# A change to a kernel

A Trainium2 kernel in Tile. Each change is traced through the code before it is run; then its result is given, and at the end why.

## The inputs

From the reference program:

~~~python
kernel_name = 'mk_gnn_resnorm_d1_gnn_r8_5393a1'
~~~

The reference program's inputs, by name, type and shape:

~~~text
x: float32 [6250, 128]
src: int32 [206250]
dst: int32 [206250]
edge_attr_32: float32 [206250, 32]
edge_attr_32_n2: float32 [206250, 32]
edge_weight: float32 [206250]
L0_gnn_rad_W1: float32 [32, 128]
L0_gnn_rad_b1: float32 [128]
L0_gnn_rad_W2: float32 [128, 128]
L0_gnn_rad_b2: float32 [128]
L0_gnn_sph_W1: float32 [32, 128]
L0_gnn_sph_b1: float32 [128]
L0_gnn_sph_W2: float32 [128, 128]
L0_gnn_sph_b2: float32 [128]
L0_gnn_Wq: float32 [128, 128]
L0_gnn_Wk: float32 [128, 128]
L0_gnn_Wv: float32 [128, 128]
~~~

## The kernel

This version passes the check below.

~~~python
import math
from contextlib import ExitStack
import numpy as np
import concourse.bass as bass
import concourse.tile as tile
from concourse import mybir
from concourse.bass import ds
from concourse.masks import make_identity
from concourse._compat import with_exitstack
F32 = mybir.dt.float32
BF16 = mybir.dt.bfloat16
U8 = mybir.dt.uint8
I32 = mybir.dt.int32
AF = mybir.ActivationFunctionType
OP = mybir.AluOpType
AX = mybir.AxisListType
PSUM = bass.MemoryType.PSUM
DRAM = bass.MemoryType.DRAM
SP = mybir.EngineType.SP
WAIT = mybir.DependencyInfo(mybir.DependencyClass.Sync, mybir.DependencyReason.DATA)
P = 128
N = 6250
D = 128
HEADS = 8
HD = D // HEADS
R = 32
E = 206250
GT = 16
QT = 4
NQ = GT // QT
NG = math.ceil(E / (P * GT))
NT = NG * GT
EG = P * GT
EQ = P * QT
QUADS = math.ceil(E / EQ)
NB = math.ceil(N / P)
NBC = 7
ROWS = (NB + 1) * P
W = 32
LB = 4
XQ = 10
RING = 16
CHECK = 20
XL = 3
NEIGHBORS = 16.0
EPS = 1e-5
SCALE = 1.0 / (math.sqrt(HD) * NEIGHBORS)
@with_exitstack
def gnn_kernel(ctx, tc, x, src, dst, weight, edges, rad_W1, rad_b1, rad_W2, rad_b2,
               sph_W1, sph_b1, sph_W2, sph_b2, Wq, Wk, Wv, out):
    nc = tc.nc
    const = ctx.enter_context(tc.tile_pool(name="const", bufs=1))
    dram = ctx.enter_context(tc.tile_pool(name="dram", bufs=1, space=DRAM))
    kv_tab = dram.tile([NB * P, 2 * D], F32, name="kv_tab")
    rel_lin = dram.tile([NT, P], BF16, name="rel_lin")
    acc = dram.tile([ROWS, D], F32, name="acc")
    wkv = const.tile([P, 2 * D], F32, name="wkv")
    wq = const.tile([P, D], F32, name="wq")
    dst_i = const.tile([P, NT], I32, name="dst_i")
    src_i = const.tile([P, NT], I32, name="src_i")
    src_x = const.tile([P, math.ceil(XQ / NQ) * GT], I32, name="src_x")
    scale = const.tile([P, NT], F32, name="scale")
    w1 = const.tile([P, D], F32, name="w1")
    w2 = const.tile([P, 2, D], F32, name="w2")
    b1 = const.tile([P, 2], F32, name="b1")
    b2 = const.tile([P, 2], F32, name="b2")
    bsum = const.tile([P, 1], F32, name="bsum")
    brow = const.tile([3, QT, D], BF16, name="brow")
    onesb = const.tile([3, P], BF16, name="onesb")
    ident = const.tile([P, P], F32, name="ident")
    col = const.tile([P, P], F32, name="col")
    row = const.tile([P, 1], F32, name="row")
    roww = const.tile([P, 1], F32, name="roww")
    ones = const.tile([P, P], F32, name="ones")
    eps = const.tile([P, 1], F32, name="eps")
    rel = const.tile([P, NT], F32, name="rel")
    gb_i = const.tile([1, NG], I32, name="gb_i")
    off = const.tile([P, NG, NQ], F32, name="off")
    rowq = const.tile([P, NG], F32, name="rowq")
    rowp = const.tile([P, NG], F32, name="rowp")
    gb = const.tile([P, NG], F32, name="gb")
    step = const.tile([P, NG - 1], F32, name="step")
    ends = const.tile([P, 8], F32, name="ends")
    general = const.tile([1, 1], I32, name="general")
    gp = ctx.enter_context(tc.tile_pool(name="group", bufs=2))
    ep = ctx.enter_context(tc.tile_pool(name="edge", bufs=2))
    aux = ctx.enter_context(tc.tile_pool(name="aux", bufs=1, space=PSUM))
    side = aux.tile([P, QT * P], F32, name="side")
    colp, rowwp = side[:, :P], side[:, P:P + 1]
    alphas = side[:, 2 * P:2 * P + QT * HEADS].rearrange("p (t h) -> p t h", h=HEADS)
    def quad_of(name, bufs, width=D):
        return ep.tile([P, QT, width], F32, name=name, bufs=bufs)
    def gather(o, table, index):
        return nc.gpsimd.indirect_dma_start(
            out=o, out_offset=None, in_=table,
            in_offset=bass.IndirectOffsetOnAxis(ap=index, axis=0))
    order = [g * NQ + j for g in range(NG) for j in (0, 2, 1, 3) if g * NQ + j < QUADS]
    r_of = {}
    feats_of, relb_of, act_of, kv_of, hot_of, hotT_of, x_of, q_of, msg_of = ({} for _ in range(9))
    po_of, part_of, to_of, tot_of, xT_of, y0_of, kq_of, pick_of, pq_of, pw_of = ({} for _ in range(10))
    def gathers(q, marks=()):
        kv = quad_of("kv", RING, 2 * D)
        for t in range(QT):
            o = gather(kv[:, t, :], kv_tab, src_i[:, q * QT + t:q * QT + t + 1])
            if marks:
                tc.add_manual_dep(o.ins, marks[t].ins.name, WAIT, reason="no gather ahead of TensorE")
        kv_of[q] = kv
    def load_feats(g, mark=None):
        feats_of[g] = gp.tile([P, EG // 2], F32, name="feats")
        o = nc.sync.dma_start(feats_of[g], edges[g])
        if mark is not None:
            tc.add_manual_dep(o.ins, mark.ins.name, WAIT, reason="one signal of TensorE a quad")
    def quads_in(g):
        return min(NQ, QUADS - g * NQ)
    def load_rel(g):
        relb_of[g] = gp.tile([P, EQ], BF16, name="relb")
        r = rel_lin[g * GT:(g + 1) * GT, :].rearrange("(j t) e -> j (t e)", j=NQ)
        nc.sync.dma_start(relb_of[g], r[:, None, :].to_broadcast([NQ, W, EQ]))
    def rows_from(table, at):
        return table.bitcast(U8).rearrange("n b -> (n b)")[ds(at, P * D * 4)].rearrange(
            "(p b) -> p b", p=P)
    def load_x(g, mark=None):
        r_of[g] = nc.values_load(gb_i[:1, g:g + 1], engines=(SP,), min_val=0, max_val=(N - P) * D * 4,
                                 skip_runtime_bounds_check_because="the table is clamped to it")
        x_of[g] = gp.tile([P, D], F32, name="x", bufs=XL + 4)
        o = nc.sync.dma_start(x_of[g].bitcast(U8), rows_from(x, r_of[g]))
        if mark is not None:
            tc.add_manual_dep(o.ins, mark.ins.name, WAIT, reason="one signal of TensorE a quad")
    manual = ctx.enter_context(ExitStack())
    manual.enter_context(tc.manual_schedule())
    nc.sync.dma_start(src_x, src[:, :math.ceil(XQ / NQ) * GT])
    nc.scalar.dma_start(wkv[:, :D], Wk)
    nc.scalar.dma_start(wkv[:, D:], Wv)
    nc.scalar.dma_start(wq, Wq)
    make_identity(nc, ident)
    nc.gpsimd.iota(col, pattern=[[1, P]], base=0, channel_multiplier=0,
                   allow_small_or_imprecise_dtypes=True)
    nc.gpsimd.iota(row, pattern=[[1, 1]], base=0, channel_multiplier=1,
                   allow_small_or_imprecise_dtypes=True)
    nc.vector.memset(ones, 1.0)
    nc.vector.memset(eps, EPS)
    nc.vector.memset(ends, 0.0)
    nc.vector.memset(onesb, 1.0)
    with tc.tile_pool(name="nodes", bufs=1) as nodes, \
            tc.tile_pool(name="nodes_ps", bufs=2, space=PSUM) as nps:
        chunks = [(c, min(QT, NB - c)) for c in range(0, NB, QT)]
        quads_x = order[:XQ]
        xs_of = {}
        smalls = []
        for i, (w, b, bb) in enumerate(((rad_W2, rad_b1, rad_b2), (sph_W2, sph_b1, sph_b2))):
            smalls += [(w2[:, i, :], w), (b1[:, i:i + 1], b[:, None]), (b2[:, i:i + 1], bb[:, None])]
        for i, w in enumerate((rad_W1, sph_W1, rad_W1, sph_W1)):
            smalls.append((w1[i * R:(i + 1) * R, :], w))
        def load_nodes(k):
            c, n = chunks[k]
            xs = ep.tile([P, EQ], F32, name="act", bufs=8).rearrange("p (t d) -> p t d", d=D)
            xs_of[k] = xs
            full = min(n, N // P - c)
            if full > 0:
                nc.sync.dma_start(xs[:, :full, :],
                                  x[c * P:(c + full) * P, :].rearrange("(p n) d -> p n d", p=P))
            if full < n:
                nc.vector.memset(xs[:, full, :], 0.0)
                nc.sync.dma_start(xs[:N - (c + full) * P, full, :], x[(c + full) * P:, :])
        def gather_x(q):
            xs_of[q, "x"] = xs = quad_of("msg", XQ)
            for t in range(QT):
                gather(xs[:, t, :], x, src_x[:, q * QT + t:q * QT + t + 1])
        def turn(k, n):
            pt = nps.tile([P, QT, P], F32, name="pt", bufs=3)
            for i in range(n):
                nc.tensor.transpose(pt[:, i, :], xs_of[k][:, i, :], ident)
            xT_of[k] = nodes.tile([P, QT, P], F32, name="xT", bufs=4)
            nc.scalar.activation(xT_of[k][:, :n, :], pt[:, :n, :], AF.Copy)
        def k_and_v(k, n):
            kvs = quad_of("kv", RING, 2 * D)
            for h in range(0, n, 2):
                m = min(2, n - h)
                pk = nps.tile([P, 2, 2 * D], F32, name="pk", bufs=3)
                for i in range(m):
                    nc.tensor.matmul(pk[:, i, :], xT_of[k][:, h + i, :], wkv, start=True, stop=True)
                nc.vector.tensor_copy(kvs[:, h:h + m, :], pk[:, :m, :])
            return kvs
        def store(k, kvs):
            c, n = chunks[k]
            nc.sync.dma_start(kv_tab[c * P:(c + n) * P, :].rearrange("(p n) d -> p n d", p=P),
                              kvs[:, :n, :])
        qb = nodes.tile([P, NG, NQ], F32, name="qb")
        relT = nodes.tile([P, math.ceil(NT / P), P], BF16, name="relT")
        df = nodes.tile([1, NG * NQ], F32, name="df")
        b_in = nodes.tile([3, 2, D], F32, name="b_in")
        b_left = nodes.tile([3, D], F32, name="b_left")
        b_part = nodes.tile([3, D], BF16, name="b_part")
        b_all = nodes.tile([3, D], F32, name="b_all")
        b_row = nodes.tile([3, 3], F32, name="b_row")
        for i, b in enumerate((rad_b2, sph_b2)):
            smalls.append((b_in[:, i, :], b[None, :].to_broadcast([3, D])))
        def bias_rows():
            nc.vector.tensor_tensor(b_left, b_in[:, 0, :], b_in[:, 1, :], op=OP.add)
            for i in range(3):
                nc.vector.tensor_copy(b_part, b_left)
                nc.vector.tensor_scalar(b_row[:, i:i + 1], row[:3], float(i), None, op0=OP.is_equal)
                if i == 0:
                    nc.vector.tensor_scalar(b_all, b_part, b_row[:, 0:1], None, op0=OP.mult)
                else:
                    nc.vector.scalar_tensor_tensor(b_all, b_part, b_row[:, i:i + 1], b_all,
                                                   op0=OP.mult, op1=OP.add)
                if i < 2:
                    nc.vector.tensor_tensor(b_left, b_left, b_part, op=OP.subtract)
            nc.vector.tensor_copy(brow, b_all[:, None, :].to_broadcast([3, QT, D]))
        def firsts():
            nc.vector.tensor_copy(df, dst_i[:1, ::QT])
        def starts():
            pq = nps.tile([P, NG * NQ], F32, name="pb", bufs=1)
            nc.tensor.matmul(pq, ones[:1, :], df, start=True, stop=True)
            nc.vector.tensor_scalar(qb.rearrange("p g j -> p (g j)"), pq, float(N - W), 0.0,
                                    op0=OP.min, op1=OP.max)
        def receivers(part):
            g = slice(part * NG // 4, (part + 1) * NG // 4)
            t = slice(g.start * GT, g.stop * GT)
            relv = rel[:, t].rearrange("p (g j t) -> p g j t", j=NQ, t=QT)
            nc.vector.tensor_copy(rel[:, t], dst_i[:, t])
            nc.vector.tensor_tensor(
                relv, relv, qb[:, g, :, None].to_broadcast([P, g.stop - g.start, NQ, QT]),
                op=OP.subtract)
        def tables():
            nc.vector.tensor_scalar(gb, qb[:, :, 0], float(N - P), None, op0=OP.min)
            nc.vector.tensor_scalar(gb_i, gb[:1], float(D * 4), None, op0=OP.mult)
            load_x(0)
            for j in range(NQ):
                b = slice(j * W, (j + 1) * W)
                nc.vector.tensor_scalar(roww[b, :], row[b, :], float(j * W), None, op0=OP.subtract)
                nc.vector.tensor_tensor(rowq[b], qb[b, :, j], gb[b], op=OP.subtract)
            nc.vector.tensor_scalar(rowq, rowq, roww, None, op0=OP.add)
            nc.vector.tensor_tensor(off, gb[:, :, None].to_broadcast([P, NG, NQ]), qb, op=OP.subtract)
            nc.vector.tensor_scalar(off, off, row, None, op0=OP.add)
            nc.vector.tensor_copy(rowwp, roww)
            nc.vector.tensor_copy(colp, col)
        def steps():
            nc.vector.tensor_tensor(step, gb[:, 1:], gb[:, :NG - 1], op=OP.subtract)
            nc.vector.tensor_scalar(rowp[:, 1:], step, -1.0, row, op0=OP.mult, op1=OP.add)
            nc.vector.memset(rowp[:, :1], -1.0)
        def turn_rel(t):
            n = min(P, NT - t)
            pt = nps.tile([P, QT, P], F32, name="pt", bufs=3)
            nc.tensor.transpose(pt[:n, 0, :], rel[:, t:t + n], ident)
            nc.scalar.activation(relT[:n, t // P, :], pt[:n, 0, :], AF.Copy)
        def store_rel(a, b):
            for i, n in ((slice(a, min(b, NT // P)), P), (slice(NT // P, b), NT % P)):
                if i.start < i.stop:
                    t = slice(i.start * P, i.start * P + (i.stop - i.start) * n)
                    nc.sync.dma_start(rel_lin[t, :].rearrange("(n p) e -> p n e", p=n), relT[:n, i, :])
        def first_rel():
            turn_rel(0)
            store_rel(0, 1)
            load_rel(0)
        AHEAD = RING - 2
        beside = {3: [firsts], 4: [starts], 5: [lambda: receivers(0)], 6: [tables],
                  7: [first_rel], 10: [lambda: load_feats(0)], 11: [steps]}
        for part in range(1, 4):
            beside.setdefault(7 + part, []).append(lambda part=part: receivers(part))
        for q in quads_x:
            gather_x(q)
        warm = nps.tile([P, NG * NQ], F32, name="pb", bufs=1)
        for _ in range(12):
            nc.tensor.transpose(warm[:, :P], ident, ident)
        for k in range(8):
            load_nodes(k)
            if k == 5:
                nc.sync.dma_start(dst_i, dst)
        work = [(k, n) for k, (c, n) in enumerate(chunks)] + [((q, "x"), QT) for q in quads_x]
        turn(*work[0])
        turn(*work[1])
        for i, (k, n) in enumerate(work):
            if i + 2 < len(work):
                turn(*work[i + 2])
            kvs = k_and_v(k, n)
            for o, w in smalls[i:i + 1]:
                nc.scalar.dma_start(o, w)
            if i >= len(chunks):
                kv_of[k[0]] = kvs
                continue
            store(k, kvs)
            if k + 8 < len(chunks):
                load_nodes(k + 8)
            if k == 4:
                nc.sync.dma_start(src_i, src)
            for f in beside.get(k, []):
                f()
            if i == len(chunks) - 1:
                nc.sync.dma_start(scale, weight)
        for q in order[XQ:AHEAD]:
            gathers(q)
        nc.vector.tensor_tensor(bsum, b2[:, 0:1], b2[:, 1:2], op=OP.add)
        bias_rows()
        for t in range(P, NT, P):
            turn_rel(t)
        store_rel(1, math.ceil(NT / P))
        nc.vector.tensor_scalar(scale, scale, SCALE, None, op0=OP.mult)
    with tc.tile_pool(name="ps", bufs=1, space=PSUM) as pp:
        def pick(g):
            n = quads_in(g)
            pick_of[g] = gp.tile([P, NQ, W], F32, name="pick")
            nc.vector.tensor_tensor(
                pick_of[g][:, :n, :], colp[:, None, :W].to_broadcast([P, n, W]),
                off[:, g, :n, None].to_broadcast([P, n, W]), op=OP.is_equal)
        def turn_q(g):
            n = quads_in(g)
            pt = pp.tile([P, EQ], F32, name="pq", bufs=2)
            o = nc.tensor.matmul(pt[:, :n * W], x_of[g], pick_of[g][:, :n, :], start=True, stop=True)
            for m in made:
                tc.declare_no_dep(o.ins, m.ins, reason="VectorE has read it")
            xT_of[g] = gp.tile([P, P], F32, name="xT")
            return lambda: nc.scalar.activation(xT_of[g][:, :n * W], pt[:, :n * W], AF.Copy)
        def make_q(g):
            n = quads_in(g) * W
            pt = pp.tile([P, EQ], F32, name="pq", bufs=2)
            nc.tensor.matmul(pt[:n, :D], xT_of[g][:, :n], wq, start=True, stop=True)
            q_of[g] = gp.tile([P, D], F32, name="q")
            return lambda: nc.scalar.activation(q_of[g][:n, :], pt[:n, :D], AF.Copy)
        def one_hots_T(g):
            hotT_of[g] = gp.tile([P, EQ], F32, name="hotT")
            nc.vector.tensor_tensor(hotT_of[g], relb_of[g], rowwp.to_broadcast([P, EQ]),
                                    op=OP.is_equal)
        def one_hots(g):
            hot_of[g] = gp.tile([P, GT, W], F32, name="hot", bufs=3)
            nc.vector.tensor_tensor(
                hot_of[g], rel[:, g * GT:(g + 1) * GT, None].to_broadcast([P, GT, W]),
                colp[:, None, :W].to_broadcast([P, GT, W]), op=OP.is_equal)
        def hidden_of(q, i):
            g, j = divmod(q, NQ)
            r0, c0 = 2 * R * (j // 2) + i * R, EQ * (j % 2)
            act_of[q, i] = pp.tile([P, EQ], F32, name="ph", bufs=2)
            return nc.tensor.matmul(act_of[q, i], w1[r0:r0 + R, :],
                                    feats_of[g][r0:r0 + R, c0:c0 + EQ], start=True, stop=True)
        made = []
        def q_at_edges(q):
            g, j = divmod(q, NQ)
            b = slice(j * W, (j + 1) * W)
            pq_of[q] = pp.tile([P, EQ], F32, name="pq", bufs=2).rearrange("p (t d) -> p t d", d=D)
            made.clear()
            for t in range(QT):
                o = nc.tensor.matmul(pq_of[q][:, t, :], hotT_of[g][b, t * P:(t + 1) * P],
                                     q_of[g][b, :], start=True, stop=True)
                made.append(o)
            return o
        def after(o, mark):
            tc.add_manual_dep(o.ins, mark.ins.name, WAIT, reason="one signal of TensorE a quad")
        def first_layers(q):
            return [hidden_of(q, i) for i in range(2)][-1]
        def silus(q, mark):
            for i in range(2):
                act = ep.tile([P, EQ], F32, name="act", bufs=8)
                o = nc.scalar.activation(act, act_of[q, i], AF.Silu, bias=b1[:, i:i + 1])
                if i == 0:
                    after(o, mark)
                act_of[q, i] = act
        def weigh(q):
            pw = pp.tile([P, EQ], F32, name="pw", bufs=2)
            nc.tensor.matmul(pw, onesb, brow.rearrange("p t d -> p (t d)"), start=True, stop=False)
            pw = pw_of[q] = pw.rearrange("p (t d) -> p t d", d=D)
            for t in range(QT):
                for i in range(2):
                    o = nc.tensor.matmul(pw[:, t, :], act_of[q, i][:, t * P:(t + 1) * P], w2[:, i, :],
                                         start=False, stop=(t == QT - 1 and i == 1))
            return o
        def multiply(q, mark=None):
            kq_of[q] = quad_of("kq", 3)
            o = nc.vector.tensor_tensor(kq_of[q], pq_of[q], kv_of[q][:, :, :D], op=OP.mult)
            if mark is not None:
                after(o, mark)
        def scores(q, t=slice(0, QT)):
            n = t.stop - t.start
            m = kq_of[q][:, t, :]
            nc.vector.tensor_tensor(m, pw_of[q][:, t, :], m, op=OP.mult)
            alpha = alphas[:, t, :]
            nc.vector.tensor_reduce(alpha, m.rearrange("p t (h e) -> p t h e", e=HD), AX.X, OP.add)
            nc.vector.tensor_tensor(
                alpha, alpha,
                scale[:, q * QT + t.start:q * QT + t.stop, None].to_broadcast([P, n, HEADS]),
                op=OP.mult)
            return alpha
        def messages(q, alpha, t=slice(0, QT)):
            if t.start == 0:
                msg_of[q] = quad_of("msg", XQ)
            nc.vector.tensor_tensor(
                msg_of[q][:, t, :].rearrange("p t (h e) -> p t h e", e=HD),
                kv_of[q][:, t, D:].rearrange("p t (h e) -> p t h e", e=HD),
                alpha[:, :, :, None].to_broadcast([P, t.stop - t.start, HEADS, HD]), op=OP.mult)
        def sum_quads(g, t, j=None):
            if g not in po_of:
                po_of[g] = pp.tile([P, D], F32, name="po")
            for j in range(NQ) if j is None else (j,):
                o = nc.tensor.matmul(po_of[g][j * W:(j + 1) * W, :], hot_of[g][:, j * QT + t, :],
                                     msg_of[g * NQ + j][:, t, :], start=(t == 0), stop=(t == QT - 1))
            return o
        def wide_one_hots(q):
            t = slice(q * QT, (q + 1) * QT)
            d = gp.tile([P, QT], F32, name="d", bufs=NQ)
            nc.vector.tensor_copy(d, dst_i[:, t])
            nc.vector.tensor_scalar(d, d, gb[:, q // NQ:q // NQ + 1], None, op0=OP.subtract)
            hot_of[q, "wide"] = ep.tile([P, EQ], F32, name="act", bufs=8).rearrange(
                "p (t r) -> p t r", r=P)
            nc.vector.tensor_tensor(hot_of[q, "wide"], d[:, :, None].to_broadcast([P, QT, P]),
                                    colp[:, None, :].to_broadcast([P, QT, P]), op=OP.is_equal)
        def sum_wide(q, t, start=False, stop=False):
            nc.tensor.matmul(po_of[q // NQ], hot_of[q, "wide"][:, t, :], msg_of[q][:, t, :],
                             start=start, stop=stop)
        def place(g):
            to = to_of[g] = gp.tile([P, 2, P], F32, name="to")
            if g < NG - 1:
                nc.vector.tensor_scalar(to[:, 0, :], colp, rowq[:, g:g + 1], None, op0=OP.is_equal)
            nc.vector.tensor_scalar(to[:, 1, :], colp, rowp[:, g:g + 1], None, op0=OP.is_equal)
        def part_sums(g):
            n = quads_in(g) * W
            part_of[g] = gp.tile([P, D], F32, name="part")
            nc.scalar.activation(part_of[g][:n, :], po_of[g][:n, :], AF.Copy)
        def sum_group(g):
            n, part, to = quads_in(g) * W, part_of[g], to_of[g]
            ph = pp.tile([P, EQ], F32, name="pq", bufs=2)
            nc.tensor.matmul(ph[:, :D], to[:n, 0, :], part[:n, :], start=True, stop=(g == 0))
            if g:
                nc.tensor.matmul(ph[:, :D], to[:, 1, :], tot_of[g - 1], start=False, stop=True)
            tot_of[g] = gp.tile([P, D], F32, name="tot")
            return lambda: nc.scalar.activation(tot_of[g], ph[:, :D], AF.Copy)
        def statistics(g):
            first = g // LB * LB if g < NG - 3 else g
            if g == first:
                y0_of[g] = (gp.tile([P, LB, D], F32, name="y0"), gp.tile([P, LB, 2], F32, name="mv"))
            y0, mv = y0_of[first]
            k = g - first + 1
            nc.vector.tensor_tensor(y0[:, k - 1, :], tot_of[g], x_of[g], op=OP.add)
            st = gp.tile([P, 6], F32, name="st")
            nc.vector.bn_stats(st, y0[:, k - 1, :])
            nc.vector.bn_aggr(mv[:, k - 1, :], st)
            if k == LB or g >= NG - 4:
                sd = gp.tile([P, LB], F32, name="sd")
                nc.scalar.activation(sd[:, :k], mv[:, :k, 1], AF.Sqrt, bias=eps)
                rs = gp.tile([P, LB], F32, name="rs")
                nc.vector.reciprocal(rs[:, :k], sd[:, :k])
                shift = gp.tile([P, LB], F32, name="shift")
                nc.vector.scalar_tensor_tensor(shift[:, :k], mv[:, :k, 0], -1.0, rs[:, :k],
                                               op0=OP.mult, op1=OP.mult)
                for i in range(k):
                    nc.scalar.activation(y0[:, i, :], y0[:, i, :], AF.Identity,
                                         scale=rs[:, i:i + 1], bias=shift[:, i:i + 1])
                    written.append((first + i, y0[:, i, :]))
        def write_rows(n=1):
            for _ in range(min(n, len(written))):
                g, y = written.pop(0)
                nc.sync.dma_start(rows_from(out, r_of.pop(g)), y.bitcast(U8))
        def outside(o, values, low, high):
            lo = gp.tile([values.shape[0], 2], F32, name="lo", bufs=2)
            nc.vector.tensor_reduce(lo[:, 0:1], values, AX.X, OP.min)
            nc.vector.tensor_reduce(lo[:, 1:2], values, AX.X, OP.max)
            nc.vector.tensor_scalar(lo[:, 0:1], lo[:, 0:1], float(low), None, op0=OP.is_lt)
            nc.vector.scalar_tensor_tensor(o, lo[:, 1:2], float(high), lo[:, 0:1],
                                           op0=OP.is_gt, op1=OP.add)
        checks = [lambda: outside(ends[:, 0:1], rel, 0, W - 1),
                  lambda: outside(ends[:, 1:2], rowq, 0, P - 1),
                  lambda: outside(ends[:, 2:3], step, 0, P),
                  lambda: outside(ends[:, 3:4], gb[:, :1], 0, 0),
                  lambda: outside(ends[:, 4:5], gb[:, NG - 1:], N - P, N - P)]
        def verdict():
            pe = pp.tile([P, D], F32, name="po")
            nc.tensor.matmul(pe[:1, :8], ones[:, :1], ends, start=True, stop=True)
            found = gp.tile([1, 1], F32, name="found")
            nc.vector.tensor_reduce(found, pe[:1, :8], AX.X, OP.add)
            nc.vector.tensor_scalar(general, found, 0.0, None, op0=OP.is_gt)
        written = []
        pick(0)
        turn_q(0)()
        make_q(0)()
        one_hots_T(0)
        one_hots(0)
        load_feats(1)
        load_rel(1)
        for g in range(1, XL):
            load_x(g)
        silus(order[0], first_layers(order[0]))
        pick(1)
        q_at_edges(order[0])
        silus(order[1], first_layers(order[1]))
        multiply(order[0])
        mark = None
        for g in range(NG):
            last = g == NG - 1
            for slot, j in enumerate((0, 2, 1, 3)):
                q = g * NQ + j
                i = g * NQ + slot
                if q >= QUADS:
                    continue
                turned, past = None, mark
                if slot == 0 and g == CHECK + len(checks) + 1:
                    verdict()
                mark = weigh(q)
                if slot == 0 and g + 1 < NG:
                    turned = turn_q(g + 1)
                if slot == 1 and 2 <= g:
                    turned = sum_group(g - 2)
                if slot == 2 and g + 1 < NG:
                    turned = make_q(g + 1)
                if 1 <= g:
                    for t in ((), (0, 1), (2, 3))[slot] if last else ((), (0, 1), (2,), (3,))[slot]:
                        mark = sum_quads(g - 1, t)
                if last and slot == 2:
                    po_of[g] = pp.tile([P, EQ], F32, name="ph", bufs=2)[:, :D]
                    for t in range(QT):
                        sum_wide(order[i - 2], t, start=(t == 0))
                if i + 2 < len(order):
                    first_layers(order[i + 2])
                if i + 1 < len(order):
                    mark = q_at_edges(order[i + 1])
                if i + 2 < len(order):
                    silus(order[i + 2], mark)
                if turned:
                    turned()
                if 1 <= g and slot == 3:
                    part_sums(g - 1)
                if i + AHEAD < len(order):
                    gathers(order[i + AHEAD], [mark] * QT)
                if i + 1 < len(order):
                    multiply(order[i + 1], mark)
                    messages(q, scores(q))
                if slot == 0:
                    if g + XL < NG:
                        load_x(g + XL, past)
                if slot == 2 and g + 2 < NG:
                    load_feats(g + 2, past)
                    load_rel(g + 2)
                if slot == 1:
                    if g + 1 < NG:
                        one_hots_T(g + 1)
                    if g + 2 < NG:
                        pick(g + 2)
                    if 1 <= g < NG - 1:
                        place(g - 1)
                    if last:
                        wide_one_hots(g * NQ + 1)
                        place(g)
                        n = nc.values_load(general, min_val=0, max_val=1)
                if last and slot == 0:
                    wide_one_hots(g * NQ + 2)
                    place(g - 1)
                write_rows()
                if slot == (2 if last else 3) and 2 <= g:
                    statistics(g - 2)
                if slot == 3:
                    if g + 1 < NG - 1:
                        one_hots(g + 1)
                    if g + 1 == NG - 1:
                        wide_one_hots((g + 1) * NQ)
                    if CHECK <= g < CHECK + len(checks):
                        checks[g - CHECK]()
        g, q = NG - 1, order[-1]
        part_sums(g - 1)
        sum_group(g - 1)()
        for t in range(QT):
            sum_wide(order[-2], t)
        nc.tensor.matmul(po_of[g], to_of[g][:, 1, :], tot_of[g - 1], start=False, stop=False)
        ys, mv, sd, rs, shift = (gp.tile([P, LB, D], F32, name="y0"), gp.tile([P, LB, 2], F32, name="mv"),
                                 *(gp.tile([P, LB], F32, name=o) for o in ("sd", "rs", "shift")))
        def moments(k, total):
            nc.vector.tensor_tensor(ys[:, k, :], total, x_of[g - 1 + k], op=OP.add)
            st = gp.tile([P, 6], F32, name="st")
            nc.vector.bn_stats(st, ys[:, k, :])
            nc.vector.bn_aggr(mv[:, k, :], st)
            nc.scalar.activation(sd[:, k:k + 1], mv[:, k, 1:2], AF.Sqrt, bias=eps)
        halves = (slice(0, QT // 2), slice(QT // 2, QT))
        messages(q, scores(q, halves[0]), halves[0])
        for t in range(QT // 2):
            sum_wide(q, t)
        moments(0, tot_of[g - 1])
        alpha = scores(q, halves[1])
        nc.vector.reciprocal(rs[:, 0:1], sd[:, 0:1])
        nc.vector.scalar_tensor_tensor(shift[:, 0:1], mv[:, 0, 0:1], -1.0, rs[:, 0:1],
                                       op0=OP.mult, op1=OP.mult)
        messages(q, alpha, halves[1])
        for t in range(QT // 2, QT):
            sum_wide(q, t, stop=(t == QT - 1))
        nc.scalar.activation(ys[:, 0, :], ys[:, 0, :], AF.Identity, scale=rs[:, 0:1],
                             bias=shift[:, 0:1])
        written.append((g - 1, ys[:, 0, :]))
        write_rows(LB)
        moments(1, po_of[g])
        nc.vector.reciprocal(rs[:, 1:2], sd[:, 1:2])
        y = ys[:, 1, :]
        nc.vector.tensor_scalar(y, y, mv[:, 1, 0:1], rs[:, 1:2], op0=OP.subtract, op1=OP.mult)
        nc.sync.dma_start(out[N - P:, :], y)
    manual.close()
    def scatter_add(index, values):
        nc.gpsimd.indirect_dma_start(out=acc, out_offset=bass.IndirectOffsetOnAxis(ap=index, axis=0),
                                     in_=values, in_offset=None, compute_op=OP.add)
    def general_group(g):
        with tc.tile_pool(name="lg", bufs=1) as lg, tc.tile_pool(name="lb", bufs=1) as lb, \
                tc.tile_pool(name="lps", bufs=1, space=PSUM) as pp:
            feats = lg.tile([P, EG // 2], F32, name="feats_l")
            nc.sync.dma_start(feats, edges[ds(g, 1)].rearrange("o p e -> (o p) e"))
            cols = ds(g * GT, GT)
            src_g = lg.tile([P, GT], I32, name="src_g")
            nc.vector.tensor_copy(src_g, src_i[:, cols])
            dst_g = lg.tile([P, GT], I32, name="dst_g")
            nc.vector.tensor_copy(dst_g, dst_i[:, cols])
            dstf_g = lg.tile([P, GT], F32, name="dstf_g")
            nc.vector.tensor_copy(dstf_g, dst_g)
            scale_g = lg.tile([P, GT], F32, name="scale_g")
            nc.vector.tensor_copy(scale_g, scale[:, cols])
            for j in range(NQ):
                kv = lb.tile([P, QT, 2 * D], F32, name="kv_l")
                qe = lb.tile([P, QT, D], F32, name="qe_l")
                xe = lb.tile([P, QT, D], F32, name="xe_l")
                for t in range(j * QT, (j + 1) * QT):
                    gather(kv[:, t % QT, :], kv_tab, src_g[:, t:t + 1])
                    gather(xe[:, t % QT, :], x, dst_g[:, t:t + 1])
                px = pp.tile([P, QT, P], F32, name="px_l")
                for t in range(QT):
                    nc.tensor.transpose(px[:, t, :], xe[:, t, :], ident)
                nc.vector.tensor_copy(xe, px)
                pq = pp.tile([P, QT, D], F32, name="pq_l")
                for t in range(QT):
                    nc.tensor.matmul(pq[:, t, :], xe[:, t, :], wq, start=True, stop=True)
                nc.vector.tensor_copy(qe, pq)
                r0, c0 = 2 * R * (j // 2), EQ * (j % 2)
                act = lb.tile([P, 2, EQ], F32, name="act_l")
                for i in range(2):
                    ph = pp.tile([P, EQ], F32, name="ph_l")
                    r = slice(r0 + i * R, r0 + (i + 1) * R)
                    nc.tensor.matmul(ph, w1[r, :], feats[r, c0:c0 + EQ], start=True, stop=True)
                    nc.scalar.activation(act[:, i, :], ph, AF.Silu, bias=b1[:, i:i + 1])
                pt = pp.tile([P, EQ], F32, name="pt_l")
                for i in range(2):
                    nc.tensor.matmul(pt, w2[:, i, :], act[:, i, :], start=(i == 0), stop=(i == 1))
                wt = act[:, 0, :]
                nc.vector.tensor_scalar(wt, pt, bsum, None, op0=OP.add)
                pw = pp.tile([P, QT, D], F32, name="pw_l")
                for t in range(QT):
                    nc.tensor.transpose(pw[:, t, :], wt[:, t * P:(t + 1) * P], ident)
                m = qe
                nc.vector.tensor_tensor(m, qe, kv[:, :, :D], op=OP.mult)
                nc.vector.tensor_tensor(m, m, pw, op=OP.mult)
                alpha = lb.tile([P, QT, HEADS], F32, name="alpha_l")
                nc.vector.tensor_reduce(alpha, m.rearrange("p t (h e) -> p t h e", e=HD), AX.X, OP.add)
                nc.vector.tensor_tensor(
                    alpha, alpha,
                    scale_g[:, j * QT:(j + 1) * QT, None].to_broadcast([P, QT, HEADS]), op=OP.mult)
                msg = xe
                nc.vector.tensor_tensor(
                    msg.rearrange("p t (h e) -> p t h e", e=HD),
                    kv[:, :, D:].rearrange("p t (h e) -> p t h e", e=HD),
                    alpha[:, :, :, None].to_broadcast([P, QT, HEADS, HD]), op=OP.mult)
                for t in range(QT):
                    d = dstf_g[:, j * QT + t:j * QT + t + 1]
                    pd = pp.tile([P, P], F32, name="pd")
                    nc.tensor.transpose(pd, d.to_broadcast([P, P]), ident)
                    same = lb.tile([P, P], F32, name="same")
                    nc.vector.tensor_scalar(same, pd, d, None, op0=OP.is_equal)
                    earlier = lb.tile([P, P], F32, name="earlier")
                    nc.vector.tensor_tensor(earlier, same, before, op=OP.mult)
                    to = lb.tile([P, 4], F32, name="to")
                    nc.vector.tensor_reduce(to[:, 0:1], earlier, AX.X, OP.max)
                    nc.vector.tensor_tensor(to[:, 1:2], spare, d, op=OP.subtract)
                    nc.vector.tensor_tensor(to[:, 2:3], to[:, 1:2], to[:, 0:1], op=OP.mult)
                    to_i = lb.tile([P, 1], I32, name="to_i")
                    nc.vector.tensor_tensor(to_i, to[:, 2:3], d, op=OP.add)
                    ps = pp.tile([P, D], F32, name="ps_l")
                    nc.tensor.matmul(ps, same, msg[:, t, :], start=True, stop=True)
                    part = lb.tile([P, D], F32, name="part_l")
                    nc.scalar.activation(part, ps, AF.Copy)
                    scatter_add(to_i, part)
    def general_rows(r):
        with tc.tile_pool(name="ln", bufs=1) as lp:
            a = lp.tile([P, D], F32, name="a")
            nc.sync.dma_start(a, acc[ds(r, P), :])
            st = lp.tile([P, 6], F32, name="st_l")
            nc.vector.bn_stats(st, a)
            mv = lp.tile([P, 2], F32, name="mv_l")
            nc.vector.bn_aggr(mv, st)
            sd = lp.tile([P, 1], F32, name="sd_l")
            nc.scalar.activation(sd, mv[:, 1:2], AF.Sqrt, bias=eps)
            rs = lp.tile([P, 1], F32, name="rs_l")
            nc.vector.reciprocal(rs, sd)
            y = lp.tile([P, D], F32, name="y_l")
            nc.vector.tensor_scalar(y, a, mv[:, 0:1], rs, op0=OP.subtract, op1=OP.mult)
            nc.sync.dma_start(out[ds(r, P), :], y)
    with tc.If(n == 0, preferred_fallthrough_block=False) as held:
        pass
    with held.Else():
        before = const.tile([P, P], F32, name="before")
        nc.vector.tensor_scalar(before, col, row, None, op0=OP.is_lt)
        spare = const.tile([P, 1], F32, name="spare")
        nc.vector.tensor_scalar(spare, row, float(NB * P), None, op0=OP.add)
        nc.sync.dma_start(acc[:N, :], x)
        with tc.For_i(0, NG, 1) as g:
            general_group(g)
        with tc.For_i(0, N - P, P) as r:
            general_rows(r)
        general_rows(N - P)
_WEIGHTS = ["rad_W1", "rad_b1", "rad_W2", "rad_b2", "sph_W1", "sph_b1", "sph_W2", "sph_b2",
            "Wq", "Wk", "Wv"]
def _columns(v, mode):
    return np.pad(np.asarray(v), (0, NT * P - E), mode=mode).reshape(NT, P).T
def _features(*both):
    halves = [np.pad(np.asarray(v), ((0, NT * P - E), (0, 0))).reshape(NG, 2, EG // 2, R)
              for v in both]
    return np.stack(halves, axis=2).transpose(0, 1, 2, 4, 3).reshape(NG, P, EG // 2)
def kernel(**inputs):
    import concourse.bacc as bacc
    from concourse.bass_utils import run_bass_kernel_spmd
    given = {
        "x": inputs["x"],
        "src": _columns(inputs["src"], "edge"),
        "dst": _columns(inputs["dst"], "edge"),
        "weight": _columns(inputs["edge_weight"], "constant"),
        "edges": _features(inputs["edge_attr_32"], inputs["edge_attr_32_n2"]),
        **{w: inputs["L0_gnn_" + w] for w in _WEIGHTS},
    }
    nc = bacc.Bacc("TRN2", target_bir_lowering=False, num_devices=1)
    arrays, args = {}, []
    for name, v in given.items():
        v = np.ascontiguousarray(v)
        arrays[f"in_{name}"] = v
        args.append(nc.dram_tensor(f"in_{name}", v.shape, mybir.dt.from_np(v.dtype),
                                   kind="ExternalInput").ap())
    out = nc.dram_tensor("out_0", (N, D), F32, kind="ExternalOutput").ap()
    with tile.TileContext(nc) as tc:
        gnn_kernel(tc, *args, out)
    return run_bass_kernel_spmd(nc, [arrays], core_ids=[0]).results[0]["out_0"]
~~~

## The check

Each version is built for the chip and then run in the instruction-level simulator with its race detector on. The run must end, and the outputs must be finite and agree with the reference within bounds. A version can fail by a data race, a semaphore race, a deadlock, NaN or inf, wrong values, a read of memory that it has not written, or a refusal by the build. The simulator fills memory that was never written with NaN and refuses most reads of bytes that still belong to an earlier tile. Tile gives a tile its slot at its first write; tiles of one tag take their slots in the order in which the code first writes them, while other ready work may be reordered; a deadlock over slots is found when the kernel is built.

## Change 1, to the kernel above

~~~diff
--- before.py
+++ after.py
@@ -39,6 +39,8 @@
 W = 32
 LB = 4
 XQ = 10
+X_FREE = 13
+X_CHUNK = 3
 RING = 16
 CHECK = 20
 XL = 3
@@ -162,16 +164,20 @@
             if full < n:
                 nc.vector.memset(xs[:, full, :], 0.0)
                 nc.sync.dma_start(xs[:N - (c + full) * P, full, :], x[(c + full) * P:, :])
-        def gather_x(q):
-            xs_of[q, "x"] = xs = quad_of("msg", XQ)
-            for t in range(QT):
-                gather(xs[:, t, :], x, src_x[:, q * QT + t:q * QT + t + 1])
+        def gather_x(q, t, mark=None):
+            if t == 0:
+                xs_of[q, "x"] = quad_of("msg", XQ)
+            o = gather(xs_of[q, "x"][:, t, :], x, src_x[:, q * QT + t:q * QT + t + 1])
+            if mark is not None:
+                tc.add_manual_dep(o.ins, mark.ins.name, WAIT, reason="a signal behind the chunk's own")
         def turn(k, n):
             pt = nps.tile([P, QT, P], F32, name="pt", bufs=3)
             for i in range(n):
                 nc.tensor.transpose(pt[:, i, :], xs_of[k][:, i, :], ident)
             xT_of[k] = nodes.tile([P, QT, P], F32, name="xT", bufs=4)
-            nc.scalar.activation(xT_of[k][:, :n, :], pt[:, :n, :], AF.Copy)
+            for h in range(0, n, 2):
+                m = slice(h, min(h + 2, n))
+                nc.scalar.activation(xT_of[k][:, m, :], pt[:, m, :], AF.Copy)
         def k_and_v(k, n):
             kvs = quad_of("kv", RING, 2 * D)
             for h in range(0, n, 2):
@@ -259,8 +265,12 @@
                   7: [first_rel], 10: [lambda: load_feats(0)], 11: [steps]}
         for part in range(1, 4):
             beside.setdefault(7 + part, []).append(lambda part=part: receivers(part))
-        for q in quads_x:
-            gather_x(q)
+        x_tiles = [(q, t) for q in quads_x for t in range(QT)]
+        behind = []
+        def gathers_x(n):
+            for _ in range(min(n, len(x_tiles))):
+                gather_x(*x_tiles.pop(0), behind.pop(0) if behind else None)
+        gathers_x(X_FREE)
         warm = nps.tile([P, NG * NQ], F32, name="pb", bufs=1)
         for _ in range(12):
             nc.tensor.transpose(warm[:, :P], ident, ident)
@@ -280,6 +290,9 @@
             if i >= len(chunks):
                 kv_of[k[0]] = kvs
                 continue
+            for _ in range(X_CHUNK):
+                behind.append(nc.tensor.transpose(side[:, 3 * P:], ident, ident))
+            gathers_x(X_CHUNK if k + 1 < len(chunks) else len(x_tiles))
             store(k, kvs)
             if k + 8 < len(chunks):
                 load_nodes(k + 8)
~~~

### Trace

1. The diff, hunk by hunk.
- Constants: `X_FREE = 13` and `X_CHUNK = 3`.
- `gather_x(q, t, mark)`: now one gather a call, tile of tag "msg" (10 slots) made at `t == 0`, optional manual dependency on a TensorE instruction.
- `turn`: one ScalarE copy of PSUM tile "pt" into "xT" becomes one per pair of blocks.
- Prologue: `x_tiles`, `behind`, `gathers_x`; 13 gathers at once.
- Node loop: per chunk, three TensorE transposes into `side[:, 3 * P:]`, then up to three gathers. `side` is the one-bank PSUM tile of pool "aux", which holds `colp`, `rowwp` and `alphas`.

2. Count of gathers. `order[:10]` is 0, 2, 1, 3, 4, 6, 5, 7, 8, 10, so `x_tiles` has 40 entries. The prologue pops 13, leaving 27. NB = 49, so there are 13 chunks. Trip k=0 appends three marks and pops three gathers, and so on: 24 are left after k=0 and 0 after k=8. From k=9 `min(n, 0)` pops nothing, and k=12 asks for `len(x_tiles)`, also 0. During the prologue `behind` is empty, so the mark is None. Afterwards each pop finds a mark: three in, three out. Marks of k=9..12 go unused. All 40 gathers are emitted.

3. Is every x tile emitted before its first read? The first x work is `work[13]`, turned by `turn(*work[i + 2])` at i=11. The last gather is emitted at i=8, and `xs_of[q, "x"]` is set at t=0 of each quad. The 13th free gather is (3, 0), so quad 3 is opened in the prologue and its t=1..3 come at k=0 through the same dictionary entry. All four blocks are written by the time of the transpose. The index operand reaches column 10*4+3 = 43 of `src_x`, which has 48. Closed.

4. Slots of "msg". Ten x tiles take ten slots, in the same relative order as before. The next user of the tag is `messages`, after the node loop. Its first tile needs the release of the first x tile, whose readers are the `turn` transposes, all earlier. The changed first-write times compete with nothing. Does "act" or "kv" change? No line of the diff touches them.

5. Cycle through the new waits? Pool holds a marked gather until a transpose of chunk k completes. PE before that transpose needs `ident` (made on Pool before all gathers), node loads on SP, "pt" released by ScalarE and "pk" released by VectorE. None waits for a Pool gather of x at k<=8: PE first needs x gathers at i=11. Pool's later gathers, `gathers(q)` for `order[10:14]`, stand after all of these. At k=8 the last marked gather follows the third transpose of k=8, and PE at i=11 is behind that. No loop.

6. Operands of the new transposes. Output `[P, 128]` F32, columns 384..511, bytes 1536..2047 of the bank: within the 2 KiB. Inputs `ident`, `ident` are F32 in SBUF, the same form as `nc.tensor.transpose(warm[:, :P], ident, ident)`. Output dtype equals input dtype. `.ins` is taken from the returned object; `matmul` and the DMA calls return objects so used, but a use of `transpose`'s return value is not otherwise printed. That is a small residue.

7. Does the write damage neighbours? `colp` is columns 0..127, `rowwp` is 128, and `alphas` runs 256..287, so 384..511 is disjoint. By the Trainium skill's PSUM page, a matmul that begins a group clears the written bits of the whole bank, never the data. VectorE and ScalarE writes neither use nor set those bits, and no matmul accumulates in `side`. So `colp` copied at k=6 survives the transposes of k=7..12.

8. Bank conflict between VectorE and TensorE on `side`? `tables` at k=6 runs `nc.vector.tensor_copy(rowwp, roww)` and `nc.vector.tensor_copy(colp, col)` on the bank that PE writes at k=6 and k=7. The PSUM page says that different engines in one bank and quadrant collide even at disjoint columns, so address-disjointness is no protection. The accesses are all to one tile, and Tile serializes any same-bank pair of two engines within a tensor. Hence the k=6 copies wait for PE's k=6 transposes, and the k=7 transposes wait for the copies.
After k=12 PE never writes `side`; `pick(0)`, the one-hots and `alphas` come later and wait for the last transpose. The only `declare_no_dep` concerns `made`, the `q_at_edges` matmuls on "pq".

9. Does the k=7 wait on VectorE close a loop? VectorE in `tables` needs `qb`, which comes from `starts` at k=4 (a PE matmul into "pb") and `dst_i` from SP. Those precede k=7 on PE. VectorE's `pk` copies of k<=6 need earlier matmuls. `load_x(0)` waits on `gb_i` on SP only; loads queued behind it on SP are needed later and `gb_i` depends on none of them. Progress follows program order.

10. First write of `side` moves from k=6 to k=0. "aux" is entered before "nodes_ps" and has its own bank: 1 + pt 3 + pk 3 + pb 1 = 8 banks, unchanged. No read of `side` precedes its own column's write: columns 384 and up are never read, and the others are written as before.

11. Split ScalarE copies. For n=4 the halves are 0:2 and 2:4; for n=1, m = slice(0, 1). All of `[:n]` is covered. Could the first half run while PE still writes blocks 2 and 3 in that bank? The activation stands after all four transposes in the code, and the same-bank serialization makes it wait for them all. A "pt" slot is reused only after both readers. `k_and_v` reads `xT_of[k][:, h + i, :]`, written by one of the two copies. Closed.

12. Semaphores. The manual edge is the `WAIT` kind that `gathers` uses on its Pool gathers with a TensorE source, and the mark precedes the gather in the code. Tile emits the signal. Completion waits for x blocks remain with `turn`. Blocking Pool only delays issue: a delayed gather uses its slot later, and no wait count is hand written.

13. Weighing. The riskiest new access is PE writing the bank of `colp` while VectorE fills it; the single `side` tile with Tile's same-bank ordering closes it, and the disjoint columns keep the values. The remaining doubt is the return value of `transpose` and the builder's handling of the extra edges. Values are unchanged: the same gathers and copies, in smaller pieces. The forecast is a pass.

Verdict before the run: it passes the check (chance of passing: 88 in 100).

### Result

The version passed the check.

## Why change 1 passed

A near version deadlocked:

~~~text
DeadlockException: Deadlock detected!
Tile pb_391 (needed by I-392, InstMatmult from kernel.py::221) is waiting for a slot of tag 'pb' (without tag= or offset=, a tile's tag is its name) of pool 'nodes_ps' (bufs=1); all of that tag's slots are held by pb_174.
If the tiles on a line above must be live at the same time, raise bufs= for their tag or give some of them another tag.
  line 738, in kernel: with tile.TileContext(nc) as tc:
~~~

From that version to this one:

~~~diff
--- before.py
+++ after.py
@@ -292,5 +292,5 @@
                 continue
             for _ in range(X_CHUNK):
-                behind.append(nc.tensor.transpose(warm[:, :P], ident, ident))
+                behind.append(nc.tensor.transpose(side[:, 3 * P:], ident, ident))
             gathers_x(X_CHUNK if k + 1 < len(chunks) else len(x_tiles))
             store(k, kvs)
~~~

The place that could most easily break is the target of the three new transposes per chunk. Here it is `side[:, 3 * P:]`. `side` is made once, alone in pool "aux", and no other tile needs its slot. Columns 384..511 miss `colp`, `rowwp` and `alphas`. VectorE's copies at k=6 share the bank, but Tile serializes same-bank pairs of two engines within a tensor.

The near version wrote `warm[:, :P]` instead. `warm` and the `pq` of `starts` both have `name="pb", bufs=1`, so they share one slot. `starts` runs at k=4, and its first write to `pq` is `nc.tensor.matmul(pq, ones[:1, :], df, ...)`. Counted from the diff's hunk headers, line 221 is that matmul, so pb_391 is `pq`, which waits while pb_174 holds the slot. The code makes only two "pb" tiles, so pb_174 is `warm`, the first of them. It cannot be released at k=4, since the transposes of k=5..12 (24 of them) still write it, and they are written after that matmul under `tc.manual_schedule()`. With `side`, the last access to `warm` is the twelfth warm-up transpose, before the node loop, so the slot is free by k=4.

The message reports the held slot, and the rule behind it is Tile's: a tile's release depends on all its accessors, so it holds its tag's slot while accesses to it remain. The build stopped, so the near version gives no program.

The trace in hindsight. The forecast was right. Step 10, with steps 7 and 8, decided it: `side` has a bank of its own, untouched columns, and Tile's ordering with VectorE. The counts stand: 40 gathers, 27 after the prologue, none after k=8, bytes 1536..2047, eight banks. One gap remains: steps 5 and 9 looked for cycles, and steps 9 and 10 named "pb", but none of them asked when `warm` gives up the single "pb" slot, the point on which the near version failed. The pass settles the doubt in step 6 about the value that `transpose` returns, and step 13's about the added edges, for build and simulator; no run on a chip is shown.

To carry over. When added instructions in a loop write an existing PSUM tile, find its tag, its `bufs` and the next tile of that tag: in a manually scheduled kernel, a last use moved past the next tile's first write on the same engine deadlocks a one-slot tag.
